# A change to a kernel

A Trainium2 kernel in raw Bass. Each change is traced through the code before it is run; then its result is given, and at the end why.

## The inputs

From the reference program:

~~~python
kernel_name = 'mk_gnn_resnorm_d1_gnn_r16_4ca5b6'
~~~

The reference program's inputs, by name, type and shape:

~~~text
x: float32 [3125, 768]
src: int32 [53125]
dst: int32 [53125]
edge_type_3: int32 [53125]
L0_gnn_W1: float32 [3, 768, 768]
L0_gnn_q1: float32 [768, 4]
L0_gnn_k1: float32 [768, 4]
L0_gnn_b1: float32 [768]
L0_gnn_W2: float32 [3, 768, 768]
L0_gnn_q2: float32 [768, 1]
L0_gnn_k2: float32 [768, 1]
L0_gnn_b2: float32 [768]
~~~

## The kernel

This version passes the check below. Parts that the changes do not touch are left out, as marked.

~~~python
from contextlib import ExitStack
import concourse.bass as bass
from concourse import mybir
# ... lines 4 to 9 stand in the diff
P = 128
BIG = 1.0e38
# ... lines 12 to 17 stand in the diff
    R = W1.shape[0]
    DC = D // P
    HALF = D // 2
    TN = 125
    NT = N // TN
    assert NT * TN == N and DC * P == D
    ETILES = -(-E // P)
    STEPS = E // P + NT
    RC = 4
    ROWS = STEPS // RC
    RL = RC * P
# ... lines 29 to 40 left out
    AHEAD = 4
    GS = 8
    KG = 11
    assert STEPS % GS == 0 and STEPS % (2 * KG) == 0
    U = 5
    WT = R * DC
    assert NT % U == 0 and NT // U >= R + 2 and DC % 3 == 0 and DC % 2 == 0
    PAT = [0, 1, 2, 0, 1]
    HEADS = [q1.shape[1], q2.shape[1]]
    HM = max(HEADS)
    HWS = [D // h + (1 if h > 1 else 2) for h in HEADS]
    ROWW = [h * w for h, w in zip(HEADS, HWS)]
    RW = max(ROWW)
    NQK = 2 * R * HM
    PIECE = D // HM
    HC0 = [w if h > 1 else PIECE for h, w in zip(HEADS, HWS)]
    UNIT = [(0, PIECE, HALF - PIECE)] + [(r, h * HALF, HALF) for r in range(R) for h in range(2)][1:]
    UNITS = len(UNIT)
    STAGED = 1 + NT * R // U
    DBANKS = 5
    assert HEADS[1] == 1 and HEADS[0] == HM and U * UNITS % DBANKS == 0 and UNITS == 2 * R
    LAYERS = [(W1, q1, k1, b1), (W2, q2, k2, b2)]
    etab = nc.dram_tensor("edge_table", (ETILES * P, 3), F32, kind="Internal").ap()
    qfill = [nc.dram_tensor(f"q_fill{l}", (STEPS * P + N, R * HEADS[l]), F32, kind="Internal").ap() for l in range(2)]
# ... lines 65 to 70 stand in the diff
        def sb(name, shape, dt=F32):
            return ctx.enter_context(nc.sbuf_tensor(name, shape, dt))
        def sem(name):
            return ctx.enter_context(nc.semaphore(name))
        banks = ctx.enter_context(nc.psum_tensor("banks", [P, 8, 512], F32))
        bank = [banks[:, i, :] for i in range(8)]
        ACCW = NT * RW
        big = sb("big", [P, ACCW])
        WORK = [DC * (NQK + R * D), 3 * DC * P, U * D]
        work = sb("work", [P, sum(WORK)])
# ... lines 81 to 84 left out
        ring = sb("ring", [P, GS, RW])
        E_BANK = [5, 0, 1, 2]
# ... lines 87 to 95 stand in the diff
        same = sb("same", [P, RL])
        flag = sb("flag", [R * HM, 8, ROWS + 1])
        EQ, EQPEN, CONT, CONTPEN, CARRY, CONTPEN_B, UNI, RUN = range(8)
        brow = sb("brow", [P, D])
        ident = sb("ident", [P, P])
# ... lines 101 to 107 stand in the diff
        o = RL * R * HM
        qf = big[0:ROWS, o:o + RL * R * HM].rearrange("r (q x) -> r q x", x=RL)
# ... lines 110 to 122 left out
        ALPHA_AT = o
        alpha = big[0:ROWS, o:o + HM * RL].rearrange("r (h x) -> r h x", h=HM)
        o += HM * RL
        AMAX_AT = o
        amax = big[0:ROWS, o:o + HM * RL].rearrange("r (h x) -> r h x", h=HM)
        o += HM * RL
        K_AT = o
# ... lines 130 to 135 left out
        s_rank, s_base, s_pos, s_new, s_at, s_last, s_lane = (k_edge[:, 5 * P + 8 + i:5 * P + 9 + i] for i in range(7))
        kring = big[:, o:o + 2 * KG * HM]
# ... lines 138 to 149 stand in the diff
        hhi = [as_numbers(ring[0:TN, 3, i * 160:(i + 1) * 160], NT) for i in range(3)]
        lo_numbers = as_numbers(ring[0:TN, 4, 64:D], TN)
# ... lines 152 to 170 left out
        def cols(n, _at=[0]):
            _at[0] += n
            assert _at[0] <= 512
            return slice(_at[0] - n, _at[0])
# ... lines 175 to 186 stand in the diff
        consts_ready, edges_loaded, pads_set, dst_loaded, qk_loaded = (sem(n) for n in
            ("consts_ready", "edges_loaded", "pads_set", "dst_loaded", "qk_loaded"))
        zeros_set, fills_zeroed, hot_ready, hot_used, counts_done, sums_done = (sem(n) for n in
            ("zeros_set", "fills_zeroed", "hot_ready", "hot_used", "counts_done", "sums_done"))
        cnt_ready, etab_src, etab_stored, steps_ready, ev_gathered, rows_ready, turned, lanes_ready = (sem(n) for n in
# ... lines 192 to 212 stand in the diff
            LS.append({**shared, **s})
        def heads(ap, h):
            return ap.rearrange("p (h w) -> p h w", h=h)
        def node_sum(l, t):
            return heads(big[0:TN, bass.ds(t * ROWW[l], ROWW[l])], HEADS[l])[:, :, 0:D // HEADS[l]]
        def turns(eng, total, per):
            n = total // per
            with eng.Fori(0, n - 1) as i:
                yield i, False
            yield n - 1, True
        block = ctx.enter_context(nc.Block())
        @block.sync
        def _(sp):
# ... lines 226 to 249 left out
            for l in range(2):
# ... lines 251 to 335 left out
                if l == 0:
                    spread = STEPS // (WT + 4)
# ... lines 338 to 366 stand in the diff
                s = LS[l]
                H = HEADS[l]
                HW = HWS[l]
                W0 = WT if l == 0 else 0
                def turn(n, xs, pair, rows):
                    pe.wait_ge(s["xT_ready"], n + 1)
                    for c in range(DC):
                        last = pe.transpose(turned_chunks(pair)[:, c * P:c * P + rows],
                                            x_slot(xs)[0:rows, c * P:(c + 1) * P], ident[0:rows, 0:rows])
                    last.then_inc(s["xT_turned"], 1)
# ... lines 377 to 443 left out
                if l == 0:
                    pe.wait_ge(rows_ready, 1)
                    for c in range(RC):
# ... lines 447 to 453 stand in the diff
                    pe.wait_ge(s["turned_taken"], 1)
                with pe.Fori(MEET, NT // U - 1) as i:
                    x_turns(i)
                x_turns(NT // U - 1, True)
                pe.wait_ge(s["w_loaded"], 16 * DC * (1 + (R - 1) * l))
                def dense(n, k, between):
                    for u, (r, first, n_cols) in enumerate(UNIT):
                        b = (UNITS * k + u) % DBANKS
                        pe.wait_ge(s["dense_out"], UNITS * n + u + 1)
                        for c in range(DC):
                            last = pe.matmul(bank[b][0:TN, 0:n_cols], xT_slot(k, TN)[:, c, :],
# ... lines 465 to 501 left out
                def turn_e(h):
                    pe.wait_ge(s["e_ready"], l + 1)
                    for c in range(RC):
                        last = pe.transpose(bank[E_BANK[h]][:, c * ROWS:(c + 1) * ROWS], amax[:, h, c * P:(c + 1) * P],
# ... lines 506 to 514 left out
                pe.sem_inc(s["step_done"], GS)
                dense_turn(NT // U - 1, True, dict(zip(spots, meets)))
                pe.wait_ge(s["dense_out"], DBANKS + UNITS * NT)
                if H > 1:
# ... lines 519 to 540 stand in the diff
            def gate(sm, value):
                act.wait_ge(sm, value)
                act.sem_inc(act_gate, 1)
# ... lines 544 to 547 left out
            nc.scalar.copy(hi_numbers, small[0:TN, c_it].unsqueeze(2).to_broadcast([TN, NT, HA])).then_inc(numbers_set, 1)
            nc.scalar.copy(lo_numbers, iota_n[0:TN, :].unsqueeze(2).to_broadcast([TN, TN, HA])).then_inc(numbers_set, 1)
            for l in range(2):
                s = LS[l]
                H = HEADS[l]
                W0 = WT if l == 0 else 0
# ... lines 554 to 561 stand in the diff
                    act.wait_ge(s["qk_done"], n + 1)
                    nc.scalar.copy(xT_slot(slot, rows), turned_chunks(pair).rearrange("p (c n) -> p c n", c=DC)[:, :, 0:rows]
# ... lines 564 to 612 left out
                act.sem_inc(s["dense_done"], 2 * UNITS)
# ... lines 614 to 616 left out
                def dense_turn(i, last_turn=False, between=()):
                    for k in range(U):
                        n = U * i + k
                        for u, (r, first, n_cols) in enumerate(UNIT):
                            unit = R * k + r
                            slot = unit % U
                            if u % 2 == 0:
                                act.wait_ge(s["staged_stored"][slot], 16 * (l * STAGED + R * i + unit // U + 1))
                            act.wait_ge(s["dense_done"], 2 * UNITS + UNITS * n + u + 1)
# ... lines 626 to 631 left out
                            nc.scalar.copy(o_, i_).then_inc(s["dense_out"], 1)
                            if (k, u) in between:
                                between[k, u]()
                act.wait_ge(s["ones_set"], l + 1)
# ... lines 636 to 666 stand in the diff
            def link(ins):
                chain[0] += 1
                ins.then_inc(pool_step, 1)
                pool.wait_ge(pool_step, chain[0])
            def gate(sm, value):
                pool.wait_ge(sm, value)
                pool.sem_inc(pool_gate, 1)
# ... lines 674 to 749 left out
            with pool.If(out_of_order > 0):
# ... lines 751 to 762 left out
                with pool.Fori(0, E // P) as i:
                    place(i, P)
# ... lines 765 to 776 stand in the diff
                pool.wait_ge(start_ready, 1)
# ... lines 778 to 785 left out
                pool.sem_inc(s["k_taken"], 2)
                def fetch(m, g, turn_):
# ... lines 788 to 790 left out
                    for j in range(KG):
                        nc.gpsimd.indirect_dma_start(
                            kring[:, (g * KG + j) * H:(g * KG + j + 1) * H], None, ktab[l],
                            bass.IndirectOffsetOnAxis(ap=kidx[:, g, j:j + 1], axis=0)).then_inc(s["k_gathered"][g], 16)
# ... lines 795 to 799 left out
                for i, last in turns(pool, STEPS // KG, 2):
                    fetch(2 * i + 1, 1, i)
                    take(2 * i, 0, i)
                    if not last:
                        fetch(2 * i + 2, 0, i + 1)
# ... lines 805 to 836 stand in the diff
            def link(ins):
                chain[0] += 1
                ins.then_inc(dve_step, 1)
                dve.wait_ge(dve_step, chain[0])
            def gate(sm, value):
                dve.wait_ge(sm, value)
                dve.sem_inc(dve_gate, 1)
            def floor(dst_f_, y, as_int):
                link(nc.vector.tensor_copy(as_int, y))
# ... lines 846 to 852 stand in the diff
            link(nc.vector.tensor_copy(dst_f, dst_i))
            link(nc.vector.tensor_scalar(d_y, dst_f, 0.5, 1.0 / TN, ALU.add, ALU.mult))
# ... lines 855 to 857 left out
            nc.vector.memset(ring[0:TN, 5:8, PIECE:HC0[0]], 1.0).then_inc(halves_set, 1)
            dve.wait_ge(consts_ready, 2)
            dve.wait_ge(numbers_set, 2)
            with dve.Fori(0, HROUNDS) as n_:
                for part in range(3):
                    dve.wait_ge(hot_used, 3 * n_ + part + 1)
                    off, n = n_ * NT + sum(HPARTS[:part]), HPARTS[part]
                    for one_hot, digit, numbers, size in ((hhi[part], d_hi_16, hi_numbers, NT), (hlo[part], d_lo_16, lo_numbers, TN)):
                        last = nc.vector.tensor_tensor(one_hot[:, :, 0:n], numbers[:, :, 0:n],
# ... lines 867 to 897 left out
            sio, ts, is_, t8, tn, ta = (small[0:ROWS, c] for c in (c_sio, c_ts, c_is, c_t8, c_tn, c_ta))
            link(nc.vector.tensor_tensor(hit, St[0:ROWS, 1:NT].unsqueeze(1).to_broadcast([ROWS, RC, NT - 1]),
# ... lines 900 to 906 stand in the diff
            link(nc.vector.tensor_scalar(y[n_], cnt[n_], 0.0, None, ALU.is_gt))
            link(nc.vector.tensor_tensor(rp[n_], rp[n_], y[n_], ALU.mult))
# ... lines 909 to 912 left out
            dve.wait_ge(ev_gathered, 16 * RC)
# ... lines 914 to 922 left out
            nc.vector.tensor_copy(ends[:, NQ:2 * NQ], key[:, RL - 1:RL].to_broadcast([ROWS, NQ])).then_inc(rows_ready, 1)
# ... lines 924 to 927 left out
            link(nc.vector.tensor_scalar(pen[r_, :], pen[r_, :], -BIG, None, ALU.mult))
            link(nc.vector.memset(flag[:, :, :], 0.0))
# ... lines 930 to 943 stand in the diff
            link(nc.vector.tensor_tensor(flag[:, CONT, 0:ROWS], flag[:, UNI, 0:ROWS], flag[:, EQ, 0:ROWS], ALU.mult))
            link(nc.vector.tensor_tensor(flag[:, CONTPEN_B, 0:ROWS], flag[:, UNI, 0:ROWS], flag[:, EQ, 1:ROWS + 1], ALU.mult))
            for a, b in ((EQPEN, EQ), (CONTPEN, CONT), (CONTPEN_B, CONTPEN_B)):
                link(nc.vector.tensor_scalar(flag[:, a, :], flag[:, b, :], -1.0, BIG, ALU.add, ALU.mult))
            dve.sem_inc(lanes_ready, 1)
            for l in range(2):
                s = LS[l]
                H = HEADS[l]
                HW = HWS[l]
                RWL = ROWW[l]
# ... lines 954 to 972 left out
                dve.sem_inc(s["qcarry_taken"], 1)
# ... lines 974 to 980 left out
                al = alpha[:, 0:H, :]
# ... lines 982 to 988 stand in the diff
                    dve.wait_ge(qk_loaded, 64)
                    w2_terms = small[:, c_w2].rearrange("p (c a) -> p c a", a=2)
                    with dve.Fori(0, R) as r:
                        dve.wait_ge(w2_ready, r + 1)
                        for c in range(DC):
                            dve.wait_ge(w2_loaded[c % 2], 16 * (DC // 2 * r + c // 2 + 1))
                            w_tile, product = ring[:, 5 + c % 2, 0:D], ring[:, 7, 0:D]
                            for a, row in enumerate((q2_row, k2_row)):
                                dve.wait_ge(w2_used, 4 + 2 * (DC * r + c) + a)
                                nc.vector.tensor_tensor_reduce(product, w_tile, row, 1.0, 0.0, ALU.mult, ALU.add,
                                                               w2_terms[:, c, a:a + 1]).then_inc(w2_used, 1)
# ... lines 1000 to 1004 left out
                    nc.vector.tensor_tensor(alpha[:, h, :], alpha[:, h, :], bank[5][0:ROWS, :], ALU.add).then_inc(s["k_added"], 1)
# ... lines 1006 to 1008 left out
                for w in range(2):
# ... lines 1010 to 1017 left out
                    nc.vector.tensor_copy(c_out[:, 0:H], amax[:, 0:H, RL - 1 if w == 0 else 0]).then_inc(s["end_ready"], 1)
# ... lines 1019 to 1026 left out
                    else:
# ... lines 1028 to 1030 left out
                        last = nc.vector.tensor_tensor(fl[:, CARRY, 0:ROWS - 1], fl[:, RUN, 1:ROWS],
                                                       fl[:, EQPEN, 1:ROWS], ALU.add)
                    last.then_inc(s["carry_ready"], 1)
                    dve.wait_ge(s["carry_turned"], 2 * l + w + 1)
# ... lines 1035 to 1037 left out
                nc.vector.tensor_tensor(al, al, amax[:, 0:H, :], ALU.subtract).then_inc(s["diff_ready"], 1)
                for h in range(H):
# ... lines 1040 to 1090 stand in the diff
                    for i, last_turn in turns(dve, NT, U):
                        for k in range(U):
                            t = U * i + k
                            if k + 2 < U or not last_turn:
                                divide(t + 2, brow[0:TN, :]).then_inc(s["u_ready"], 1)
                            e = ring[0:TN, PAT[k], 0:D]
                            dve.wait_ge(s["exp_ready"], t + 1)
                            nc.vector.tensor_scalar(e, e, 1.0, -1.0, ALU.min, ALU.add).then_inc(s["e_set"], 1)
                            dve.wait_ge(s["e_set"], t + 1)
                            gate(LS[1]["xT_turned"], t + 1)
# ... lines 1101 to 1154 stand in the diff
    import numpy as np
    import concourse.bacc as bacc
# ... lines 1157 to 1168 left out
~~~

## The check

Each version is built for the chip and then run in the instruction-level simulator with its race detector on. The run must end, and the outputs must be finite and agree with the reference within bounds. A version can fail by a data race, a semaphore race, a deadlock, NaN or inf, wrong values, a read of memory that it has not written, or a refusal by the build. The simulator fills memory that was never written with NaN and refuses most reads of bytes that still belong to an earlier tile.

## Change 1, to the kernel above

~~~diff
--- before.py
+++ after.py
@@ -4,6 +4,7 @@
 F32 = mybir.dt.float32
 BF16 = mybir.dt.bfloat16
 I32 = mybir.dt.int32
+I16 = mybir.dt.int16
 ALU = mybir.AluOpType
 ACT = mybir.ActivationFunctionType
 AX = mybir.AxisListType
@@ -12,6 +13,8 @@
 SLOPE = 0.2
 SOFTMAX_EPS = 1e-16
 NORM_EPS = 1e-5
+ROOT_GUESS = float(0x5F3759DF)
+ROOT_STEPS = 3
 def rgat_kernel(nc, x, src, dst, etype, W1, q1, k1, b1, W2, q2, k2, b2, out):
     N, D = x.shape
     E = src.shape[0]
@@ -65,6 +68,7 @@
     ktab = [nc.dram_tensor(f"k_table{l}", (N * R, HEADS[l]), F32, kind="Internal").ap() for l in range(2)]
     xrtab = [nc.dram_tensor(f"xr_table{l}", (N * R, ROWW[l]), F32, kind="Internal").ap() for l in range(2)]
     cursor = nc.dram_tensor("cursor", (N + P, 1), F32, kind="Internal").ap()
+    step_tiles = nc.dram_tensor("step_tiles", (STEPS,), I16, kind="Internal").ap()
     xttab = [nc.dram_tensor(f"x_turned{l}", (N - U * TN, DC * P), F32, kind="Internal").ap() for l in range(2)]
     ctx = ExitStack()
     with ctx:
@@ -87,9 +91,11 @@
         qk_node = sb("qk_node", [P, NT, 2 * R * HM])
         qkw = sb("qkw", [P, DC, 2, HM])
         row_idx = sb("row_idx", [P, STEPS], I32)
-        dloc = sb("dloc", [P, STEPS + AHEAD])
-        wE = sb("wE", [P, STEPS + AHEAD, HM])
-        acc_at = sb("acc_at", [RC, 2, ROWS], I32)
+        dloc = sb("dloc", [P, STEPS])
+        wE = sb("wE", [P, STEPS, HM])
+        tile_of = sb("tile_of", [1, STEPS], I16)
+        tile_end = sb("tile_end", [1, NT], I32)
+        nothing = sb("nothing", [P, 1])
         ev = wE[0:ROWS, 0:RC * P * 3 // HM, :].rearrange("r a b -> r (a b)").rearrange("r (c j a) -> r c j a", c=RC, a=3)
         rel = sb("rel", [P, RL])
         pen = sb("pen", [P, RL + 1])
@@ -101,7 +107,6 @@
         iota_n = sb("iota_n", [P, TN])
         start_at = sb("start_at", [P, NT], I32)
         kidx = sb("kidx", [P, 2, KG], I32)
-        gidx = sb("gidx", [P, 2, GS // 2], I32)
         small = sb("small", [P, 512])
         zeros = big[:, 0:STEPS * R * HM]
         qf_raw = big[0:ROWS, 0:RL * R * HM]
@@ -138,12 +143,20 @@
         o += 2 * KG * HM
         key = big[0:ROWS, o:o + RL]
         assert o + RL <= ACCW
-        deviation = same[0:TN, 14 * U:15 * U]
         one_hots = [work[:, sum(WORK) - AHEAD * h * TN:].rearrange("p (s h n) -> p s h n", s=AHEAD, h=h) for h in HEADS]
-        hot = work[:, sum(WORK) - AHEAD * (HM + 1) * TN:sum(WORK) - AHEAD * HM * TN].rearrange("p (s n) -> p s n", s=AHEAD)
-        assert AHEAD * (HM + 1) * TN <= WORK[2] and NT * D + AHEAD * HEADS[1] * TN <= sum(WORK)
+        gaps = work[:, sum(WORK) - 2 * AHEAD * TN:sum(WORK) - AHEAD * TN].rearrange("p (s n) -> p s n", s=AHEAD)
+        assert AHEAD * HM * TN <= WORK[2] and U * D + 2 * AHEAD * TN <= sum(WORK)
+        SLOTS = 4
+        slots = banks.rearrange("p (s b) x -> p s (b x)", s=SLOTS)
+        HCUT = [HEADS[0] // 2 * HWS[0], D // 2]
         def residual(t):
-            return work[0:TN, bass.ds(t * D, D)]
+            return work[0:TN, (t % U) * D:(t % U + 1) * D]
+        def finished(t):
+            return big[0:TN, (t % U) * D:(t % U + 1) * D]
+        summed = big[0:TN, U * D:(U + 1) * D]
+        def slot_sum(l, t):
+            w = max(HCUT[l], ROWW[l] - HCUT[l])
+            return slots[0:TN, t % SLOTS, :].rearrange("p (b x) -> p b x", b=2)[:, :, 0:w]
         HA = HPARTS[0] + HPARTS[0] % 2
         as_numbers = lambda ap, n: ap.bitcast(BF16)[:, 0:n * HA].rearrange("p (n a) -> p n a", a=HA)
         hlo = [as_numbers(ring[0:TN, i, 0:D], TN) for i in range(3)]
@@ -175,12 +188,12 @@
         c_cnt, c_tot = cols(NT + 1), cols(NT + 1)
         c_inc, c_rp, c_y, c_f, c_St, c_cur = (cols(NT) for _ in range(6))
         c_it, c_t125, c_trash = (cols(NT) for _ in range(3))
-        c_sio, c_ts, c_is, c_t8, c_tn, c_ta = (cols(RC) for _ in range(6))
+        c_sio, c_ts, c_is, c_t8, c_tn, c_ta, c_t1 = (cols(RC) for _ in range(7))
         c_ends = cols(2 * R * HM)
         c_last = cols(R * HM)
         c_carry = cols(R * HM)
         c_z = cols(NT * HM)
-        c_mv = cols(2 * NT)
+        c_norm = cols(24)
         c_w2 = cols(2 * DC)
         dve_step, pool_step, act_gate, pool_gate, dve_gate = (sem(n) for n in
             ("dve_step", "pool_step", "act_gate", "pool_gate", "dve_gate"))
@@ -192,21 +205,22 @@
             ("cnt_ready", "etab_src", "etab_stored", "steps_ready", "ev_gathered", "rows_ready", "turned", "lanes_ready"))
         start_ready, cursor_ready, sort_step, sort_moved = (sem(n) for n in
             ("start_ready", "cursor_ready", "sort_step", "sort_moved"))
+        ends_ready, tiles_stored, tiles_ready = (sem(n) for n in ("ends_ready", "tiles_stored", "tiles_ready"))
         shared = {n: sem(n) for n in
                   ("ones_set q_scattered q_loaded k_stored k_ready qend_ready qend_turned qcarry_ready qcarry_turned "
-                   "qcarry_taken k_added turned_taken w0_loaded end_ready end_turned carry_ready carry_turned diff_ready e_ready w_ready sums_zeroed "
-                   "brow_loaded w_loaded k_turned e_turned x_used x_added S_built").split()}
+                   "qcarry_taken k_added turned_taken w0_loaded end_ready end_turned carry_ready carry_turned diff_ready e_ready w_ready "
+                   "brow_loaded w_loaded k_turned e_turned").split()}
         for n in ("x_loaded", "drow_loaded", "staged_stored"):
             shared[n] = [sem(f"{n}{i}") for i in range(U)]
         w2_ready = sem("w2_ready")
-        halves_set, w2_used, var_ready, dev_ready, numbers_set = (sem(n) for n in
-            ("halves_set", "w2_used", "var_ready", "dev_ready", "numbers_set"))
+        halves_set, w2_used, numbers_set = (sem(n) for n in
+            ("halves_set", "w2_used", "numbers_set"))
         w2_loaded = [sem(f"w2_loaded{i}") for i in range(2)]
         LS = []
         for l in range(2):
             s = {n: sem(f"{n}_{l}") for n in
                  ("xT_turned xT_ready qk_done qk_copied kidx_staged k_taken dense_done dense_out "
-                  "hot_built gidx_staged step_done sum_added h_ready e_set " + ("u_ready exp_ready" if l == 0 else "h_out")).split()}
+                  "hot_built step_done slot_free h_ready " + ("tile_taken u_ready exp_ready e_set" if l == 0 else "gap_set h_out")).split()}
             for n, k in (("row_loaded", U if l == 0 else 0), ("k_gathered", 2),
                          ("row_gathered", GS), ("half_stored", 3), ("h_stored", 0 if l == 0 else U), ("xT_stored", U)):
                 s[n] = [sem(f"{n}{i}_{l}") for i in range(k)]
@@ -338,29 +352,21 @@
                     sp.wait_ge(s["dense_done"], UNITS * (NT + 2))
                     for r in range(R):
                         for c in range(DC):
-                            sp.wait_ge(s["sum_added"], AHEAD + spread * (DC * r + c + 1))
+                            sp.wait_ge(s["step_done"], GS + spread * (DC * r + c + 1))
                             sp.dma_start(w_cols(r, 0, D)[:, c, :], W2[r, c * P:(c + 1) * P, :]
                                          ).then_inc(LS[1]["w0_loaded" if r == 0 else "w_loaded"], 16)
                 else:
+                    sp.wait_ge(s["dense_done"], UNITS * (NT + 2))
+                    for t in range(U):
+                        sp.dma_start(residual(t), x[t * TN:(t + 1) * TN, :]).then_inc(s["x_loaded"][t], 16)
+                    for t in range(NT):
+                        sp.wait_ge(s["h_out"], t + 1)
+                        sp.dma_start(out[t * TN:(t + 1) * TN, :], finished(t)).then_inc(s["h_stored"][t % U], 16)
+                        if t + U < NT:
+                            sp.dma_start(residual(t + U), x[(t + U) * TN:(t + U + 1) * TN, :]
+                                         ).then_inc(s["x_loaded"][t % U], 16)
                     for k in range(U):
-                        sp.sem_inc(s["h_stored"][k], 16)
-                    sp.wait_ge(s["dense_done"], UNITS * (NT + 2))
-                    spread = STEPS // (NT + 2)
-                    for k in range(U):
-                        sp.sem_inc(s["x_loaded"][k], 16)
-                    with sp.Fori(0, NT // U) as i:
-                        for k in range(U):
-                            t = U * i + k
-                            sp.wait_ge(s["sum_added"], AHEAD + spread * t + 1)
-                            sp.wait_ge(s["x_loaded"][k], 16 * (i + 1))
-                            sp.dma_start(residual(t), x[bass.ds(t * TN, TN), :]).then_inc(s["x_loaded"][k], 16)
-                    with sp.Fori(0, NT // U) as i:
-                        for k in range(U):
-                            sp.wait_ge(s["h_out"], U * i + k + 1)
-                            sp.dma_start(out[bass.ds((U * i + k) * TN, TN), :],
-                                         ring[0:TN, k, 0:D]).then_inc(s["h_stored"][k], 16)
-                    for k in range(U):
-                        sp.wait_ge(s["h_stored"][k], 16 * (1 + NT // U))
+                        sp.wait_ge(s["h_stored"][k], 16 * (NT // U))
         @block.tensor
         def _(pe):
             for l in range(2):
@@ -447,7 +453,6 @@
                         pe.transpose(bank[2][:, c * ROWS:(c + 1) * ROWS], ev[:, c, :, 0], ident[0:ROWS, 0:ROWS])
                         pe.transpose(bank[3][:, c * ROWS:(c + 1) * ROWS], ev[:, c, :, 2], ident[0:ROWS, 0:ROWS])
                     ends = small[0:ROWS, c_ends]
-                    pe.transpose(bank[4][0:RC, 256:256 + ROWS], small[0:ROWS, c_ta], ident[0:ROWS, 0:ROWS])
                     pe.transpose(bank[4][0:R * HM, 384:384 + ROWS], ends[:, 0:R * HM], ident[0:ROWS, 0:ROWS])
                     pe.transpose(bank[5][0:R * HM, 0:ROWS], ends[:, R * HM:2 * R * HM], ident[0:ROWS, 0:ROWS]
                                  ).then_inc(turned, 1)
@@ -519,22 +524,22 @@
                     for h in range(H):
                         turn_e(h)
                 pe.wait_ge(s["w_ready"], l + 1)
-                HB2 = ROWW[l] // 2
+                pieces = ([(h, h * HW, HW, h // (H // 2) * 512 + h % (H // 2) * HW) for h in range(H)] if H > 1 else
+                          [(0, 0, HCUT[l], 0), (0, HCUT[l], ROWW[l] - HCUT[l], 512)])
+                sums = banks.rearrange("p b x -> p (b x)")
+                pe.wait_ge(tiles_ready, 16)
                 with pe.Fori(0, STEPS // GS) as i:
+                    _, tiles = nc.values_load_multi_w_load_instructions(
+                        tile_of[0:1, bass.ds(GS * i, GS)], engines=[mybir.EngineType.PE], min_val=1, max_val=NT)
                     for j in range(GS):
                         st = GS * i + j
-                        slot = j % AHEAD
+                        at = (tiles[j] % SLOTS) * (512 * 8 // SLOTS)
                         pe.wait_ge(s["row_gathered"][j], 16 * (i + 1))
-                        pe.wait_ge(s["S_built"] if H > 1 else s["hot_built"], st + 1 + (AHEAD if H > 1 else 0))
-                        pe.wait_ge(s["sum_added"], st + 1)
-                        for half in range(2):
-                            for m in range(max(H // 2, 1)):
-                                h = half * (H // 2) + m
-                                w = HW if H > 1 else HB2
-                                last = pe.matmul(bank[2 * slot + half][0:TN, m * w:(m + 1) * w],
-                                                 one_hots[l][:, slot, h, :],
-                                                 ring[:, j, half * HB2 + m * w:half * HB2 + (m + 1) * w],
-                                                 start=True, stop=True)
+                        pe.wait_ge(s["hot_built"], st + 1 + (0 if H > 1 else AHEAD))
+                        pe.wait_ge(s["slot_free"], tiles[j])
+                        for h, first, w, to in pieces:
+                            last = pe.matmul(sums[0:TN, bass.ds(at + to, w)], one_hots[l][:, j % AHEAD, h, :],
+                                             ring[:, j, first:first + w], start=False, stop=False, skip_group_check=True)
                         last.then_inc(s["step_done"], 1)
         @block.scalar
         def _(act):
@@ -554,8 +559,6 @@
                 act.sem_inc(s["xT_ready"], 2)
                 act.sem_inc(s["qk_copied"], 2)
                 act.sem_inc(s["dense_out"], DBANKS)
-                if H > 1:
-                    act.sem_inc(s["S_built"], AHEAD)
                 act.sem_inc(s["qk_done"], 2)
                 def take(n, pair, slot, rows):
                     act.wait_ge(s["xT_turned"], n + 1 + (3 if l == 0 else U))
@@ -636,31 +639,39 @@
                 with act.Fori(0, NT // U - 1) as i:
                     dense_turn(i)
                 dense_turn(NT // U - 1, True, {(U - 1, 4 if H > 1 else 1): exponentials})
-                if H > 1:
-                    act.wait_ge(s["w_ready"], l + 1)
-                    with act.Fori(0, STEPS // GS) as i:
+                act.wait_ge(s["w_ready"], l + 1)
+                if l == 0:
+                    def clear(t):
+                        nc.scalar.copy(slot_sum(0, t), nothing[0:TN, :].unsqueeze(2).to_broadcast([TN, 2, HCUT[0]])
+                                       ).then_inc(s["slot_free"], 1)
+                    for t in range(1, SLOTS + 1):
+                        clear(t)
+                    act.wait_ge(ends_ready, 1)
+                    for t in range(NT):
+                        act.wait_ge(s["step_done"], act.value_load(tile_end[0:1, t:t + 1], min_val=1, max_val=STEPS) + GS)
+                        nc.scalar.copy(big[0:TN, t * ROWW[0]:(t + 1) * ROWW[0]].rearrange("p (b x) -> p b x", b=2), slot_sum(0, t + 1)
+                                       ).then_inc(s["tile_taken"], 1)
+                        if t + SLOTS < NT:
+                            act.wait_ge(s["tile_taken"], t + 1)
+                            clear(t + 1)
+                else:
+                    def distance(st, slot):
+                        nc.scalar.activation(gaps[:, slot, :], iota_n[:, :], ACT.Abs, scale=-1.0,
+                                             bias=dloc[:, bass.ds(st, 1)]).then_inc(s["gap_set"], 1)
+                    act.sem_inc(s["hot_built"], AHEAD)
+                    distance(0, 0)
+                    for i, last_turn in turns(act, STEPS, GS):
                         for j in range(GS):
                             st = GS * i + j
-                            slot = j % AHEAD
-                            act.wait_ge(s["hot_built"], st + 1)
+                            if j < GS - 1 or not last_turn:
+                                gate(s["hot_built"], st + 2)
+                                distance(st + 1, (j + 1) % AHEAD)
+                            act.wait_ge(s["gap_set"], st + 1)
                             gate(s["step_done"], st + 1 + GS - AHEAD)
-                            for h in range(H):
-                                last = nc.scalar.activation(one_hots[l][:, slot, h, :], hot[:, slot, :], ACT.Copy,
-                                                            scale=wE[:, bass.ds(st, 1), h:h + 1].rearrange("p a b -> p (a b)"))
-                            last.then_inc(s["S_built"], 1)
-                if l == 1:
-                    mv = small[0:TN, c_mv].rearrange("p (t a) -> p t a", a=2)
-                    for i, last_turn in turns(act, NT, U):
-                        for k in range(U):
-                            t = U * i + k
-                            if k == 0:
-                                act.wait_ge(var_ready, i + 1)
-                                nc.scalar.activation(deviation, deviation, ACT.Sqrt).then_inc(dev_ready, 1)
-                                act.wait_ge(s["h_ready"], i + 1)
-                            gate(s["h_stored"][k], 16 * (i + 1))
-                            m = mv[:, bass.ds(t, 1), :].rearrange("p a b -> p (a b)")
-                            nc.scalar.activation(heads(ring[0:TN, k, 0:D], H), node_sum(l, t), ACT.Identity,
-                                                 scale=m[:, 1:2], bias=m[:, 0:1]).then_inc(s["h_out"], 1)
+                            nc.scalar.activation(one_hots[l][:, j % AHEAD, 0, :], gaps[:, j % AHEAD, :], ACT.Relu,
+                                                 scale=wE[:, bass.ds(st, 1), 1:2].rearrange("p a b -> p (a b)"),
+                                                 bias=wE[:, bass.ds(st, 1), 0:1].rearrange("p a b -> p (a b)")
+                                                 ).then_inc(s["hot_built"], 1)
         @block.gpsimd
         def _(pool):
             chain = [0]
@@ -765,12 +776,15 @@
                 if E % P:
                     place(E // P, E % P)
             pool.wait_ge(steps_ready, 1)
+            pool.dma_start(step_tiles.rearrange("(r c) -> r c", c=RC), small[0:ROWS, c_t1].bitcast(I16)[:, 0:RC]).then_inc(tiles_stored, 16)
             etab_rows = etab.rearrange("(i j) a -> i (j a)", j=P)
             for c in range(RC):
                 nc.gpsimd.indirect_dma_start(
                     ev[:, c, :, :].rearrange("r j a -> r (j a)"), None, etab_rows,
                     bass.IndirectOffsetOnAxis(ap=small[0:ROWS, c_is].bitcast(I32)[:, c:c + 1], axis=0),
                 ).then_inc(ev_gathered, 16)
+            pool.wait_ge(tiles_stored, 16)
+            pool.dma_start(tile_of[0:1, :], step_tiles.rearrange("(o s) -> o s", o=1)).then_inc(tiles_ready, 16)
             for l in range(2):
                 s = LS[l]
                 H = HEADS[l]
@@ -805,32 +819,14 @@
                     take(2 * i + 1, 1, i)
                 pool.wait_ge(s["k_taken"], 2 + STEPS // KG)
                 pool.sem_inc(s["k_ready"], 1)
-                pool.wait_ge(s["k_added"], HM * l + H)
-                nc.gpsimd.memset(big[0:TN, K_AT:ACCW], 0.0).then_inc(s["sums_zeroed"], 1)
-                pool.wait_ge(s["e_ready"], l + 1)
-                nc.gpsimd.memset(big[0:TN, ALPHA_AT:AMAX_AT], 0.0).then_inc(s["sums_zeroed"], 1)
                 for i in range(U):
                     pool.wait_ge(s["staged_stored"][i], 16 * (l + 1) * STAGED)
-                half = GS // 2
-                with pool.Fori(0, STEPS // GS) as i:
-                    for g in range(2):
-                        m = 2 * i + g
-                        gate(s["step_done"], half * (m + 1))
-                        nc.gpsimd.tensor_copy(gidx[:, g, :], row_idx[:, bass.ds(m * half, half)]
-                                              ).then_inc(s["gidx_staged"], 1)
-                        gate(s["gidx_staged"], m + 1)
-                        for j in range(half):
-                            nc.gpsimd.indirect_dma_start(
-                                ring[:, g * half + j, 0:ROWW[l]], None, xrtab[l],
-                                bass.IndirectOffsetOnAxis(ap=gidx[:, g, j:j + 1], axis=0)
-                            ).then_inc(s["row_gathered"][g * half + j], 16)
-                if l == 1:
-                    pool.wait_ge(s["brow_loaded"], 16 * (l + 1))
-                    with pool.Fori(0, NT // U) as i:
-                        for k in range(U):
-                            t = U * i + k
-                            gate(s["x_loaded"][k], 16 * (i + 2))
-                            nc.gpsimd.tensor_tensor(residual(t), residual(t), brow[0:TN, :], ALU.add).then_inc(s["x_added"], 1)
+                for st in range(STEPS):
+                    if st >= GS:
+                        pool.wait_ge(s["step_done"], st + 1)
+                    nc.gpsimd.indirect_dma_start(
+                        ring[:, st % GS, 0:ROWW[l]], None, xrtab[l],
+                        bass.IndirectOffsetOnAxis(ap=row_idx[:, st:st + 1], axis=0)).then_inc(s["row_gathered"][st % GS], 16)
         @block.vector
         def _(dve):
             chain = [0]
@@ -846,7 +842,6 @@
                 link(nc.vector.tensor_copy(dst_f_, as_int))
                 link(nc.vector.tensor_tensor(y, dst_f_, y, ALU.is_gt))
                 link(nc.vector.tensor_tensor(dst_f_, dst_f_, y, ALU.subtract))
-            dve.sem_inc(LS[1]["x_used"], U)
             link(nc.vector.memset(rows_i[:, 0:2, :], 0))
             nc.vector.memset(rows_i[:, 2, :], PAD_DST).then_inc(pads_set, 1)
             dve.wait_ge(dst_loaded, 16)
@@ -900,7 +895,10 @@
                                          sio.unsqueeze(2).to_broadcast([ROWS, RC, NT - 1]), ALU.is_le))
             link(nc.vector.tensor_reduce(ts, hit, AX.X, ALU.add))
             link(nc.vector.tensor_tensor(ta, sio, ts, ALU.subtract))
+            link(nc.vector.tensor_scalar(small[0:ROWS, c_t1].bitcast(I16)[:, 0:RC], ts, 1.0, None, ALU.add))
             nc.vector.tensor_copy(is_.bitcast(I32), ta).then_inc(steps_ready, 1)
+            link(nc.vector.memset(tile_end[:, :], STEPS))
+            nc.vector.tensor_copy(tile_end[0:1, 0:NT - 1], St[0:1, 1:NT]).then_inc(ends_ready, 1)
             n_ = slice(0, TN)
             link(nc.vector.tensor_tensor(rp[n_], rp[n_], small[n_, c_t125], ALU.add))
             link(nc.vector.tensor_tensor(rp[n_], rp[n_], small[n_, c_trash], ALU.subtract))
@@ -930,14 +928,12 @@
             dve.wait_ge(turned, 1)
             link(nc.vector.tensor_copy(flag[:, RUN, 0:ROWS], bank[5][0:NQ, 0:ROWS]))
             link(nc.vector.tensor_copy(flag[:, CARRY, 0:ROWS], bank[4][0:NQ, 384:384 + ROWS]))
-            for l in range(2):
-                link(nc.vector.tensor_scalar(acc_at[:, l, :], bank[4][0:RC, 256:256 + ROWS], float(ROWW[l]), None, ALU.mult))
+            link(nc.vector.memset(nothing[:, :], 0.0))
             link(nc.vector.tensor_copy(row_idx[:, :].rearrange("p (r c) -> p c r", c=RC),
                                        bank[2][:, 0:STEPS].rearrange("p (c r) -> p c r", c=RC)))
             link(nc.vector.tensor_copy(dloc[:, 0:STEPS].rearrange("p (r c) -> p c r", c=RC),
                                        bank[3][:, 0:STEPS].rearrange("p (c r) -> p c r", c=RC)))
             dve.sem_inc(LS[0]["turned_taken"], 1)
-            link(nc.vector.memset(dloc[:, STEPS:], -1.0))
             k0 = flag[:, CARRY, 0:ROWS]
             link(nc.vector.tensor_tensor(flag[:, EQ, 1:ROWS], k0[:, 1:ROWS], flag[:, RUN, 0:ROWS - 1], ALU.is_equal))
             link(nc.vector.tensor_tensor(flag[:, UNI, 0:ROWS], k0, flag[:, RUN, 0:ROWS], ALU.is_equal))
@@ -982,7 +978,6 @@
                 link(nc.vector.tensor_tensor(al, qf[:, 0:H, :], qf[:, H:2 * H, :], ALU.add))
                 for r in range(2, R):
                     link(nc.vector.tensor_tensor(al, al, qf[:, r * H:(r + 1) * H, :], ALU.add))
-                nc.vector.memset(big[0:TN, 0:ALPHA_AT], 0.0).then_inc(s["sums_zeroed"], 1)
                 if l == 0:
                     dve.sem_inc(w2_used, 4)
                     dve.sem_inc(w2_ready, 1)
@@ -1040,51 +1035,34 @@
                     dve.wait_ge(s["e_turned"], HM * l + h + 1)
                     link(nc.vector.tensor_copy(wE[:, 0:STEPS, h].rearrange("p (r c) -> p c r", c=RC),
                                                bank[E_BANK[h]][:, 0:STEPS].rearrange("p (c r) -> p c r", c=RC)))
-                link(nc.vector.memset(wE[:, STEPS:, :], 0.0))
+                if H == 1:
+                    link(nc.vector.tensor_scalar(wE[:, 0:STEPS, 1], wE[:, 0:STEPS, 0], -1.0, None, ALU.mult))
                 dve.sem_inc(s["w_ready"], 1)
-                nc.vector.memset(big[0:TN, AMAX_AT:K_AT], 0.0).then_inc(s["sums_zeroed"], 1)
-                dve.sem_inc(s["sum_added"], AHEAD)
                 dve.wait_ge(s["dense_done"], UNITS * (NT + 2))
-                def one_hot(st, slot):
-                    at = dloc[:, bass.ds(st, 1)]
-                    if H > 1:
-                        dve.wait_ge(s["S_built"], st + 1)
-                        nc.vector.tensor_scalar(hot[:, slot, :], iota_n[:, :], at, None, ALU.is_equal
-                                                ).then_inc(s["hot_built"], 1)
-                    else:
-                        dve.wait_ge(s["step_done"], st + 1 + GS - AHEAD)
-                        nc.vector.tensor_scalar(one_hots[l][:, slot, 0, :], iota_n[:, :], at,
-                                                wE[:, bass.ds(st, 1), 0:1].rearrange("p a b -> p (a b)"),
-                                                ALU.is_equal, ALU.mult).then_inc(s["hot_built"], 1)
-                for j in range(AHEAD):
-                    one_hot(j, j)
-                dve.wait_ge(s["sums_zeroed"], 4 * (l + 1))
-                with dve.Fori(0, STEPS // GS) as i:
-                    for j in range(GS):
-                        st = GS * i + j
-                        one_hot(st + AHEAD, j % AHEAD)
-                        at = dve.value_load(acc_at[j % RC:j % RC + 1, l, bass.ds(i * (GS // RC) + j // RC, 1)],
-                                            min_val=0, max_val=(NT - 1) * RWL)
-                        dve.wait_ge(s["step_done"], GS + st + 1)
-                        dve.wait_ge(s["sum_added"], AHEAD + st)
-                        tile = big[0:TN, bass.ds(at, RWL)].rearrange("p (a w) -> p a w", a=2)
-                        nc.vector.tensor_tensor(tile, tile, banks[0:TN, 2 * (j % AHEAD):2 * (j % AHEAD) + 2, 0:RWL // 2],
-                                                ALU.add).then_inc(s["sum_added"], 1)
-                dve.wait_ge(s["sum_added"], AHEAD + STEPS)
-                z = small[0:TN, c_z][:, 0:NT * H]
-                link(nc.vector.tensor_scalar(z.rearrange("p (t h) -> p t h", h=H),
-                                             big[0:TN, 0:NT * RWL].rearrange("p (t h w) -> p t h w", t=NT, h=H)[:, :, :, D // H],
-                                             SOFTMAX_EPS, None, ALU.add))
-                link(nc.vector.reciprocal(z, z))
-                dve.wait_ge(s["brow_loaded"], 16 * (l + 1))
-                def divide(t, add):
-                    for h in range(H):
-                        u = node_sum(l, t)[:, h, :]
-                        last = nc.vector.scalar_tensor_tensor(out=u, in0=u, scalar=z[:, bass.ds(t * H + h, 1)],
-                                                              in1=add[:, h * (D // H):(h + 1) * (D // H)],
-                                                              op0=ALU.mult, op1=ALU.add)
-                    return last
                 if l == 0:
+                    with dve.Fori(0, STEPS // GS) as i:
+                        for j in range(GS):
+                            st = GS * i + j
+                            dve.wait_ge(s["step_done"], st + 1 + GS - AHEAD)
+                            nc.vector.scalar_tensor_tensor(
+                                out=one_hots[l][:, j % AHEAD, :, :], in0=iota_n[:, :].unsqueeze(1).to_broadcast([P, H, TN]),
+                                scalar=dloc[:, bass.ds(st, 1)],
+                                in1=wE[:, bass.ds(st, 1), :].rearrange("p a h -> p (a h)").unsqueeze(2).to_broadcast([P, H, TN]),
+                                op0=ALU.is_equal, op1=ALU.mult).then_inc(s["hot_built"], 1)
+                    dve.wait_ge(s["tile_taken"], NT)
+                    z = small[0:TN, c_z][:, 0:NT * H]
+                    link(nc.vector.tensor_scalar(z.rearrange("p (t h) -> p t h", h=H),
+                                                 big[0:TN, 0:NT * RWL].rearrange("p (t h w) -> p t h w", t=NT, h=H)[:, :, :, D // H],
+                                                 SOFTMAX_EPS, None, ALU.add))
+                    link(nc.vector.reciprocal(z, z))
+                    dve.wait_ge(s["brow_loaded"], 16 * (l + 1))
+                    def divide(t, add):
+                        for h in range(H):
+                            u = node_sum(l, t)[:, h, :]
+                            last = nc.vector.scalar_tensor_tensor(out=u, in0=u, scalar=z[:, bass.ds(t * H + h, 1)],
+                                                                  in1=add[:, h * (D // H):(h + 1) * (D // H)],
+                                                                  op0=ALU.mult, op1=ALU.add)
+                        return last
                     dve.sem_inc(s["h_ready"], 2)
                     divide(0, brow[0:TN, :]).then_inc(s["u_ready"], 1)
                     divide(1, brow[0:TN, :]).then_inc(s["u_ready"], 1)
@@ -1101,54 +1079,46 @@
                             nc.vector.scalar_tensor_tensor(out=heads(x_slot(k)[0:TN, :], H), in0=node_sum(l, t), scalar=0.0,
                                                            in1=heads(e, H), op0=ALU.max, op1=ALU.add).then_inc(s["h_ready"], 1)
                 else:
-                    stats = same[0:TN, 0:12 * U].rearrange("p (t a) -> p t a", a=12)
-                    tile_mv = same[0:TN, 12 * U:14 * U].rearrange("p (t a) -> p t a", a=2)
-                    mv = small[0:TN, c_mv].rearrange("p (t a) -> p t a", a=2)
-                    PER_TURN = 3 * U + 1
-                    def with_residual(t):
-                        gate(s["x_added"], t + 1)
-                        divide(t, residual(t)).then_inc(s["x_used"], 1)
-                    def statistics(t, k):
-                        gate(s["x_used"], U + t + 1)
+                    stats = same[0:TN, 0:12].rearrange("p (a b) -> p a b", a=2)
+                    tile_mv = same[0:TN, 12:14]
+                    z, var, root, product = (small[0:TN, c_norm][:, i:i + 1] for i in range(4))
+                    halves = summed.rearrange("p (a x) -> p a x", a=2)
+                    dve.wait_ge(s["brow_loaded"], 16 * (l + 1))
+                    def clear(t):
+                        nc.vector.memset(slot_sum(1, t), 0.0).then_inc(s["slot_free"], 1)
+                    def with_bias(t):
+                        dve.wait_ge(s["x_loaded"][t % U], 16 * (t // U + 1))
+                        link(nc.vector.tensor_tensor(residual(t), residual(t), brow[0:TN, :], ALU.add))
+                    for t in range(1, SLOTS + 1):
+                        clear(t)
+                    with_bias(0)
+                    for t in range(NT):
+                        ps = slot_sum(1, t + 1)
+                        dve.wait_ge(s["step_done"], dve.value_load(tile_end[0:1, t:t + 1], min_val=1, max_val=STEPS) + GS)
+                        link(nc.vector.tensor_scalar(z, ps[:, 1, HALF:HALF + 1], SOFTMAX_EPS, None, ALU.add))
+                        link(nc.vector.reciprocal(z, z))
+                        link(nc.vector.scalar_tensor_tensor(out=halves, in0=ps[:, :, 0:HALF], scalar=z,
+                                                            in1=residual(t).rearrange("p (a x) -> p a x", a=2),
+                                                            op0=ALU.mult, op1=ALU.add))
+                        if t + SLOTS < NT:
+                            clear(t + 1)
                         for half in range(2):
-                            nc.vector.bn_stats(stats[:, k, 6 * half:6 * half + 6],
-                                               node_sum(l, t)[:, 0, half * HALF:(half + 1) * HALF]).then_inc(s["e_set"], 1)
-                    def variances(i):
-                        gate(s["e_set"], PER_TURN * i + 2 * U)
-                        for k in range(U):
-                            nc.vector.bn_aggr(tile_mv[:, k, :], stats[:, k, :].rearrange("p (a b) -> p a b", a=2)
-                                              ).then_inc(s["e_set"], 1)
-                        dve.wait_ge(s["e_set"], PER_TURN * i + 3 * U)
-                        nc.vector.tensor_scalar(deviation, tile_mv[:, :, 1], NORM_EPS, None, ALU.add).then_inc(var_ready, 1)
-                    def inverses(i):
-                        dve.wait_ge(dev_ready, i + 1)
-                        nc.vector.reciprocal(deviation, deviation).then_inc(s["e_set"], 1)
-                    def factors(i, between):
-                        turn_mv = mv[:, bass.ds(U * i, U), :]
-                        gate(s["e_set"], PER_TURN * (i + 1) + between)
-                        nc.vector.scalar_tensor_tensor(out=turn_mv[:, :, 0], in0=tile_mv[:, :, 0], scalar=-1.0,
-                                                       in1=deviation, op0=ALU.mult, op1=ALU.mult)
-                        nc.vector.tensor_scalar(turn_mv[:, :, 1], deviation, 1.0, None, ALU.mult).then_inc(s["h_ready"], 1)
-                    def norm_turn(i, first=False, last=False):
-                        for k in range(U):
-                            t = U * i + k
-                            if k < U - 1 or not last:
-                                with_residual(t + 1)
-                            if not first and k == 0:
-                                variances(i - 1)
-                            if not first and k == 2:
-                                factors(i - 1, 4)
-                            statistics(t, k)
-                            if not first and k == 1:
-                                inverses(i - 1)
-                    with_residual(0)
-                    norm_turn(0, first=True)
-                    with dve.Fori(1, NT // U - 1) as i:
-                        norm_turn(i)
-                    norm_turn(NT // U - 1, last=True)
-                    variances(NT // U - 1)
-                    inverses(NT // U - 1)
-                    factors(NT // U - 1, 0)
+                            link(nc.vector.bn_stats(stats[:, half, :], halves[:, half, :]))
+                        link(nc.vector.bn_aggr(tile_mv, stats))
+                        link(nc.vector.tensor_scalar(var, tile_mv[:, 1:2], NORM_EPS, None, ALU.add))
+                        link(nc.vector.tensor_scalar(product.bitcast(I32), var.bitcast(I32), 1, None, ALU.logical_shift_right))
+                        link(nc.vector.tensor_scalar(root.bitcast(I32), product.bitcast(I32), -1.0, ROOT_GUESS, ALU.mult, ALU.add))
+                        for _ in range(ROOT_STEPS):
+                            link(nc.vector.scalar_tensor_tensor(out=product, in0=root, scalar=var, in1=root,
+                                                                op0=ALU.mult, op1=ALU.mult))
+                            link(nc.vector.tensor_scalar(product, product, -0.5, 1.5, ALU.mult, ALU.add))
+                            link(nc.vector.tensor_tensor(root, root, product, ALU.mult))
+                        if t >= U:
+                            dve.wait_ge(s["h_stored"][t % U], 16 * (t // U))
+                        nc.vector.tensor_scalar(finished(t), summed, tile_mv[:, 0:1], root, ALU.subtract, ALU.mult
+                                                ).then_inc(s["h_out"], 1)
+                        if t + 1 < NT:
+                            with_bias(t + 1)
 _INS = ["x", "src", "dst", "edge_type_3", "L0_gnn_W1", "L0_gnn_q1", "L0_gnn_k1", "L0_gnn_b1",
         "L0_gnn_W2", "L0_gnn_q2", "L0_gnn_k2", "L0_gnn_b2"]
 def kernel(**inputs):
~~~

### Trace

1. Hunks in order.
 - Adds I16, root constants and the DRAM array `step_tiles`. `dloc`/`wE` lose their tail; `acc_at`/`gidx` go; `tile_of`, `tile_end`, `nothing` arrive.
 - `hot` and `deviation` go; `gaps`, four two-bank PSUM `slots`, `finished` and `summed` arrive. `small` gains RC columns and trades `c_mv` for 24.
 - Semaphores: `ends_ready`, `tiles_stored`, `tiles_ready`, `slot_free`, `tile_taken`, `gap_set` added; `sum_added`, `S_built`, `sums_zeroed` and others removed.
 - SP: W2 loads paced by `step_done`; layer 1 loads x and stores output with five slots.
 - PE: matmuls accumulate with `start=False` at a runtime slot. ACT: clears and evacuates slots in layer 0, builds one-hots in layer 1.
 - Pool: stores and reloads the tile list, issues unrolled gathers. DVE: step tiles, tile ends, layer-0 one-hots, layer-1 normalisation.

2. Geometry. `E_BANK` has four entries, so HM=4. DC divisible by 6 and the widths in use fit D=768. Layer 0: HW=193, ROWW=772, HCUT=386. Layer 1: HW=770, HCUT=384, remainder 386. Both halves fit a 512-column bank. The ones column 768 lands at 768-384=384 in the second bank, and DVE reads `ps[:, 1, HALF:HALF + 1]`, also 384. Layer-0 head 3 goes to 512+193, which the two-way copy restores at 579. Shapes agree.

3. Does accumulation with `start=False` begin correctly? The Trainium skill's PSUM page says that such a matmul adds where `has_written` is set and overwrites where clear, and that a zero seed is safe either way. Every slot is cleared over 386 columns of both banks on 125 partitions, whose quadrants the matmuls share. Columns of different heads are disjoint. Correct with either bit state.

4. Slot counts. Initial clears give `slot_free`=4. PE waits for `tiles[j]`, 1 to NT. After tile number 1 is taken, `clear(1)` makes 5, which admits tile 5, also slot 1. For zero-based t, `clear(t+1)` makes t+5; the last is t=NT-5, giving NT. `tile_end[t]` is St[t+1] and the wait adds GS, matching PE's initial increment of 8. The last end is STEPS. Layer 0 waits `tile_taken >= t+1` before clearing; layer 1 links the PSUM reads first. Other PE writes then use other banks.

5. Tile list. `ts` counts starts at or below the step, so `ts+1` lies in 1..NT; it is linked before `steps_ready`. Pool waits 16 on `tiles_stored`, reloads, and PE waits for `tiles_ready`. The `(r c)` order matches `row_idx`. The registers load contiguous int16 elements of a written row. `nothing` is memset before `w_ready`; `tile_end` is written before `ends_ready`. No unwritten operand appears.

6. Gathers. Step 8 waits `step_done >= 9`, meaning 8+1: step 0 has completed. The first eight have no step wait. Could DVE still use ring slots 5 to 7 for W2 products? All staging stores must finish first; the last ACT copies follow `exponentials` in layer 0, which follows DVE's `diff_ready`, after the W2 work. That indirect chain replaces the removed `k_added` and `e_ready` waits.

7. Layer-0 one-hots. For st=4, DVE waits 4+1+8-4=9, so step 0 is done before slot 0 is replaced. PE waits `hot_built >= st+1`. Four heads of 125 columns times four slots take 2000 of 3840 tail elements. The broadcasts have shape [128,4,125].

8. Layer-1 one-hots. `hot_built` starts at 4; before `distance(st+1)` ACT waits st+2, so relu st-3, the last reader of that gap slot, is done. At st=3 that is 5, relu 0 complete. PE waits st+5, one-hot st complete. The last trip skips only the distance beyond STEPS. Relu(w-w*|n-d|) gives w at equality and exactly zero for integer gaps of one or more, since the exponential weights are nonnegative. The gap area and `residual` are disjoint by the assertion.

9. Normalisation. `x_loaded` is reset nowhere, but the former layer-1 code's own dummy 16 and its gates of 16*(i+2) fit a semaphore starting at zero; now t=0 waits 16, t=5 waits 32. SP overwrites a residual only after `h_out`. `finished(5)` waits 16 on `h_stored[0]`, and the final total is 16*(NT/U). The shifted-bit guess followed by three Newton steps tolerates fp32 rounding of large integers. Only one tensor input comes from PSUM in each DVE operation.

10. Layer-1 initial clears: can DVE write banks that ACT is still draining? DVE waits `dense_done >= UNITS*(NT+2)`, which says the matmuls finished, not the copies. For H=1 the exponentials precede the last copies, so `w_ready` alone does not close it. The remaining candidate is `brow_loaded >= 32`. The final staging stores must be issued by SP: neither ACT nor Pool shows any after the last turn. They require ACT's copies. Whether the layer-1 bias load follows them stands in omitted SP lines. If it does, the clears are ordered; if it precedes them, a bank conflict is possible. This stays open.

11. Layer-0 clears have no equivalent problem: PE waits for `dense_out` of every copy before `turn_e`, DVE waits for `e_turned` and finishes reading the E banks before `w_ready`, and ACT waits for `w_ready` before clearing. ACT is strict FIFO by the skill's tensor-engine page. PE resumes those banks only after `slot_free`. Writes to `big` also follow `w_ready`, after its alpha and amax readers.

12. Weighing: counts, widths, accumulation and reuse all close. The riskiest new access is DVE's initial `clear` in layer 1; the printed line standing before it is `dve.wait_ge(s["brow_loaded"], 16 * (l + 1))`, effective if SP issues that load after staging. No certain fault is shown, so a pass is forecast, with a PSUM race as the main alternative.

Verdict before the run: it passes the check (chance of passing: 64 in 100).

### Result

The version failed with a data race.

~~~text
PsumBankConflict: PSUM bank conflict (core 0): DVE WRITE(banks) and the earlier Activation READ(banks) both use PSUM bank 2, partitions 0-31, and nothing orders them: the earlier instruction is Activation instruction #571 and engine DVE is only synchronized with Activation instructions through #569.
Prior Instruction I-6146 : ACT TensorCopy wait:S[dense_done_1]>=160 out=[dt.float32@ring_set+2700:[[6176, 125], [1, 384]]] in=[dt.float32@banks_set+1024:[[4096, 125], [1, 384]]]  update:S[dense_out_1]++1
Current Instruction I-11884 : DVE Memset wait:S[brow_loaded]>=32 out=[dt.float32@banks_set+1024:[[4096, 125], [512, 2], [1, 386]]] mode=Const constant=0  update:S[slot_free_1]++1
~~~

## Trying a fix

Step 10 left this open, and the run closes it. The prior read is ACT's copy after `dense_done_1` 160; the current write is `clear(1)` on bank 2, behind `brow_loaded` 32, and DVE is ordered after ACT only through #569, not #571. The repair must count ACT's copies, `dense_out`.

~~~diff
--- before.py
+++ after.py
@@ -1084,4 +1084,5 @@
                     z, var, root, product = (small[0:TN, c_norm][:, i:i + 1] for i in range(4))
                     halves = summed.rearrange("p (a x) -> p a x", a=2)
+                    dve.wait_ge(s["dense_out"], DBANKS + UNITS * NT)
                     dve.wait_ge(s["brow_loaded"], 16 * (l + 1))
                     def clear(t):
~~~

ACT adds DBANKS once and one per dense copy, so DBANKS + UNITS * NT means that every layer-1 copy has left PSUM before the first clear; PE already waits for the same total. No deadlock is visible: DVE raises `w_ready` first, and the remaining copies need only PE and the stores. Layer 0 clears on ACT itself. The remaining risk is a later fault in the gathers or the normalisation that this conflict hid. Chance of passing: 80 in 100.

The patched version passed the check.

The pass confirms that DVE's missing wait on `dense_out` was the fault, and no later fault showed in the simulator; the patched version was not run on a chip. The patch cures it and keeps the change. `clear(1)` on banks 2 and 3 now also waits for the last copy, from bank 4, which `clear(2)` needs anyway. The message shows `brow_loaded` as the memset's own wait; it does not say that this wait supplies the order through #569. That the remaining copies "need only PE and the stores" leans on left-out lines.

## Why change 1 failed

The deciding rule is on the Trainium skill's PSUM page: two engines on one bank and quadrant need an order between them, whatever else has finished. Before the change DVE read the sums from PSUM only after `step_done`, which PE raises for its sum matmuls behind its own wait for `dense_out`. The initial memsets of layer 1 stand before any such wait. A chip is exposed too: an overlap gives error 1004 and wrong data to the reader, and an earlier memset destroys the dense result before it is staged.

The trace in hindsight. Step 10 found the right pair of accesses but left the order of the bias load open. Step 12 then called the wait on `brow_loaded` "effective if SP issues that load after staging" and forecast a pass, although no printed line gave the load that order.

The printed code pointed the other way: PE has `pe.wait_ge(s["dense_out"], DBANKS + UNITS * NT)` before its sum matmuls, and no printed DVE line replaced that protection for the initial clears.

Step 12's remark that no certain fault was shown undervalued an access with no printed ordering. Its statement that reuse closes was false, since step 10 had left the reuse of the dense banks by the layer-1 clears open. Step 11 holds for layer 0, where ACT clears only behind `w_ready`, which follows PE's wait for `dense_out`.

To carry over. When a change lets an engine write PSUM banks that another engine has been reading, check that a wait, or a chain of waits, orders the write after the last of those reads; a count of the finished matmuls whose results they read, or a chain through an instruction issued before the last copies, does not by itself cover them.
